# Attention phase: waits for the query-row tiles and head transposes that share one PSUM bank

A Trainium2 kernel in raw Bass, reviewed for correctness before it was run.

## The reference

~~~python
import numpy as np
import jax
import jax.numpy as jnp
def _softmax(x, axis=-1):
    return jax.nn.softmax(x, axis=axis)
def _gelu(x):
    return jax.nn.gelu(x, approximate=True)
def _silu(x):
    return jax.nn.silu(x)
def _sigmoid(x):
    return jax.nn.sigmoid(x)
def _layernorm(x, axis=-1, eps=1e-05):
    m = jnp.mean(x, axis=axis, keepdims=True)
    v = jnp.var(x, axis=axis, keepdims=True)
    return (x - m) / jnp.sqrt(v + eps)
def _scatter_add(tgt, idx, src, axis=0):
    return tgt.at[idx].add(src)
def _segment_sum(src, seg, n):
    return jax.ops.segment_sum(src, seg, n)
kernel_name = 'mk_hybrid_d1_jaxref_r8_a56867'
def setup_inputs(seed: int=0):
    np.random.seed(seed)
    _w = jnp.asarray
    def _L0_attn_a_setup():
        import jax, jax.numpy as jnp
        import numpy as np
        key = jax.random.key(seed)
        k1, k2, k3, k4 = jax.random.split(key, 4)
        batch, n_channels, t = (4, 256, 256)
        n_blocks, block_size, ks = (128, 64, 16)
        n_block_row = n_channels // block_size
        x = jax.random.normal(k1, (batch, n_channels, t), dtype=jnp.float32)
        block_values = jax.random.normal(k2, (n_blocks, block_size, block_size, ks), dtype=jnp.float32) * 0.05
        cols = jax.random.randint(k3, (n_blocks,), 0, n_block_row, dtype=jnp.int32)
        rows = jax.random.randint(k4, (n_blocks,), 0, n_block_row, dtype=jnp.int32)
        return {'x': x, 'block_values': block_values, 'cols': cols, 'rows': rows}
    _L0_attn_a_in = _L0_attn_a_setup()
    def _L0_attn_b_setup():
        import jax, jax.numpy as jnp
        import numpy as np
        B, T, D_MODEL = (2, 256, 256)
        N_HEADS, N_KV_HEADS, HEAD_DIM = (16, 4, 128)
        N_REP = N_HEADS // N_KV_HEADS
        EPS = 1e-06
        def _qknorm(t, scale):
            norm = jax.lax.rsqrt(jnp.mean(t * t, axis=-1, keepdims=True) + EPS)
            return t * norm * scale
        key = jax.random.key(seed)
        ks = jax.random.split(key, 5)
        return {'x': jax.random.normal(ks[0], (B, T, D_MODEL), dtype=jnp.float32), 'Wq': jax.random.normal(ks[1], (N_HEADS * HEAD_DIM, D_MODEL), dtype=jnp.float32) * 0.02, 'Wk': jax.random.normal(ks[2], (N_KV_HEADS * HEAD_DIM, D_MODEL), dtype=jnp.float32) * 0.02, 'Wv': jax.random.normal(ks[3], (N_KV_HEADS * HEAD_DIM, D_MODEL), dtype=jnp.float32) * 0.02, 'Wo': jax.random.normal(ks[4], (D_MODEL, N_HEADS * HEAD_DIM), dtype=jnp.float32) * 0.02, 'q_scale': jnp.ones((HEAD_DIM,), dtype=jnp.float32), 'k_scale': jnp.ones((HEAD_DIM,), dtype=jnp.float32)}
    _L0_attn_b_in = _L0_attn_b_setup()
    def _L0_ffn_setup():
        import jax, jax.numpy as jnp
        import numpy as np
        from jax import lax
        H = 256
        I = 176
        E = 16
        TOP_K = 6
        IS = 2 * I
        def _swiglu(x, w13_, w2_):
            gu = x @ w13_.T
            g, u = jnp.split(gu, 2, axis=-1)
            return jax.nn.silu(g) * u @ w2_.T
        key = jax.random.key(seed)
        ks = jax.random.split(key, 6)
        return {'hidden_states': jax.random.normal(ks[0], (1, 256, H), jnp.float32), 'gate_w': jax.random.normal(ks[1], (E, H), jnp.float32) * 0.02, 'w13': jax.random.normal(ks[2], (E, 2 * I, H), jnp.float32) * 0.02, 'w2': jax.random.normal(ks[3], (E, H, I), jnp.float32) * 0.02, 'sw13': jax.random.normal(ks[4], (2 * IS, H), jnp.float32) * 0.02, 'sw2': jax.random.normal(ks[5], (H, IS), jnp.float32) * 0.02}
    _L0_ffn_in = _L0_ffn_setup()
    _d = {'L0_attn_a_x': _L0_attn_a_in['x'], 'L0_attn_a_block_values': _L0_attn_a_in['block_values'], 'L0_attn_a_cols': _L0_attn_a_in['cols'], 'L0_attn_a_rows': _L0_attn_a_in['rows'], 'L0_attn_b_Wq': _L0_attn_b_in['Wq'], 'L0_attn_b_Wk': _L0_attn_b_in['Wk'], 'L0_attn_b_Wv': _L0_attn_b_in['Wv'], 'L0_attn_b_Wo': _L0_attn_b_in['Wo'], 'L0_attn_b_q_scale': _L0_attn_b_in['q_scale'], 'L0_attn_b_k_scale': _L0_attn_b_in['k_scale'], 'L0_ffn_gate_w': _L0_ffn_in['gate_w'], 'L0_ffn_w13': _L0_ffn_in['w13'], 'L0_ffn_w2': _L0_ffn_in['w2'], 'L0_ffn_sw13': _L0_ffn_in['sw13'], 'L0_ffn_sw2': _L0_ffn_in['sw2']}
    _x0 = _d['L0_attn_a_x']
    _d['L0_attn_a_x'] = jax.random.normal(jax.random.fold_in(jax.random.key(seed), 1), (2, 512, 256), dtype=_x0.dtype)
    del _x0
    return _d
def reference(L0_attn_a_x, L0_attn_a_block_values, L0_attn_a_cols, L0_attn_a_rows, L0_attn_b_Wq, L0_attn_b_Wk, L0_attn_b_Wv, L0_attn_b_Wo, L0_attn_b_q_scale, L0_attn_b_k_scale, L0_ffn_gate_w, L0_ffn_w13, L0_ffn_w2, L0_ffn_sw13, L0_ffn_sw2):
    def _L0_attn_a_ref(x, block_values, cols, rows):
        import jax, jax.numpy as jnp
        import numpy as np
        batch, n_channels, t = x.shape
        n_blocks, bs, _, ks = block_values.shape
        n_block_row = -(-n_channels // bs)
        pad = n_block_row * bs - n_channels
        if pad > 0:
            x = jnp.pad(x, ((0, 0), (0, pad), (0, 0)))
        xb = x.reshape(batch, n_block_row, bs, t)
        x_unfold = xb[:, cols].reshape(batch, n_blocks * bs, t)
        W = block_values.reshape(n_blocks * bs, bs, ks)
        o = jax.lax.conv_general_dilated(x_unfold, W, window_strides=(1,), padding=[(ks - 1, 0)], dimension_numbers=('NCH', 'OIH', 'NCH'), feature_group_count=n_blocks)
        o = o.reshape(batch, n_blocks, bs, t)
        y = jnp.zeros((batch, n_block_row, bs, t), o.dtype).at[:, rows].add(o)
        y = y.reshape(batch, n_block_row * bs, t)
        return y[:, :n_channels, :]
    def _L0_attn_b_ref(x, Wq, Wk, Wv, Wo, q_scale, k_scale):
        import jax, jax.numpy as jnp
        import numpy as np
        B, T, D_MODEL = (2, 256, 256)
        N_HEADS, N_KV_HEADS, HEAD_DIM = (16, 4, 128)
        N_REP = N_HEADS // N_KV_HEADS
        EPS = 1e-06
        def _qknorm(t, scale):
            norm = jax.lax.rsqrt(jnp.mean(t * t, axis=-1, keepdims=True) + EPS)
            return t * norm * scale
        b, t, _ = x.shape
        q = (x @ Wq.T).reshape(b, t, N_HEADS, HEAD_DIM).transpose(0, 2, 1, 3)
        k = (x @ Wk.T).reshape(b, t, N_KV_HEADS, HEAD_DIM).transpose(0, 2, 1, 3)
        v = (x @ Wv.T).reshape(b, t, N_KV_HEADS, HEAD_DIM).transpose(0, 2, 1, 3)
        q = _qknorm(q, q_scale)
        k = _qknorm(k, k_scale)
        k = jnp.repeat(k, N_REP, axis=1)
        v = jnp.repeat(v, N_REP, axis=1)
        scale = 1.0 / np.sqrt(HEAD_DIM).astype(np.float32)
        scores = jnp.einsum('bhtd,bhsd->bhts', q, k) * scale
        causal = jnp.tril(jnp.ones((t, t), dtype=bool))
        scores = jnp.where(causal, scores, jnp.finfo(scores.dtype).min)
        attn = jax.nn.softmax(scores, axis=-1)
        out = jnp.einsum('bhts,bhsd->bhtd', attn, v)
        out = out.transpose(0, 2, 1, 3).reshape(b, t, N_HEADS * HEAD_DIM)
        return out @ Wo.T
    def _L0_ffn_ref(hidden_states, gate_w, w13, w2, sw13, sw2):
        import jax, jax.numpy as jnp
        import numpy as np
        from jax import lax
        H = 256
        I = 176
        E = 16
        TOP_K = 6
        IS = 2 * I
        def _swiglu(x, w13_, w2_):
            gu = x @ w13_.T
            g, u = jnp.split(gu, 2, axis=-1)
            return jax.nn.silu(g) * u @ w2_.T
        B, S, Hd = hidden_states.shape
        x = hidden_states.reshape(-1, Hd)
        T = x.shape[0]
        scores = jax.nn.softmax(x @ gate_w.T, axis=-1)
        topk_w, topk_ids = lax.top_k(scores, TOP_K)
        topk_w = topk_w / (topk_w.sum(-1, keepdims=True) + 1e-20)
        combine = jnp.einsum('tk,tke->te', topk_w, jax.nn.one_hot(topk_ids, E, dtype=topk_w.dtype))
        def body(acc, ew):
            w13_e, w2_e, c_e = ew
            y = _swiglu(x, w13_e, w2_e)
            return (acc + c_e[:, None] * y, None)
        out, _ = lax.scan(body, jnp.zeros_like(x), (w13, w2, combine.T))
        out = out + _swiglu(x, sw13, sw2)
        return out.reshape(B, S, Hd)
    x = L0_attn_a_x
    x = x + _L0_attn_a_ref(_layernorm(x, axis=-1), L0_attn_a_block_values, L0_attn_a_cols, L0_attn_a_rows)
    x = x + _L0_ffn_ref(_layernorm(x, axis=-1), L0_ffn_gate_w, L0_ffn_w13, L0_ffn_w2, L0_ffn_sw13, L0_ffn_sw2)
    x = x + _L0_attn_b_ref(_layernorm(x, axis=-1), L0_attn_b_Wq, L0_attn_b_Wk, L0_attn_b_Wv, L0_attn_b_Wo, L0_attn_b_q_scale, L0_attn_b_k_scale)
    x = x + _L0_ffn_ref(_layernorm(x, axis=-1), L0_ffn_gate_w, L0_ffn_w13, L0_ffn_w2, L0_ffn_sw13, L0_ffn_sw2)
    return x
_drawn_inputs = setup_inputs
def setup_inputs(seed=0):
    import zlib
    import numpy as np
    out = dict(_drawn_inputs(seed))
    spreads = {'L0_attn_b_q_scale': (1.0, 0.6), 'L0_attn_b_k_scale': (1.0, 0.6)}
    factors = {'L0_attn_b_Wq': 8.0,
     'L0_attn_b_Wk': 8.0,
     'L0_attn_b_Wv': 6.618,
     'L0_attn_b_Wo': 6.627,
     'L0_ffn_gate_w': 8.0,
     'L0_ffn_w13': 8.0,
     'L0_ffn_w2': 8.0,
     'L0_ffn_sw13': 8.0,
     'L0_ffn_sw2': 8.0}
    for name, (base, spread) in spreads.items():
        noise = np.random.default_rng([zlib.crc32(name.encode()), seed]).standard_normal(out[name].shape)
        drawn = base * np.exp(spread * noise) if base else spread * noise
        out[name] = jnp.asarray(drawn.astype(out[name].dtype))
    for name, factor in factors.items():
        out[name] = (out[name] * factor).astype(out[name].dtype)
    return out
~~~

## The kernel before

This version failed with a data race:

~~~text
PsumBankConflict: PSUM bank conflict (core 0): PE WRITE(bank3) and the earlier Activation READ(bank3) both use PSUM bank 3, partitions 0-31, and nothing orders them: the earlier instruction is Activation instruction #351 and engine PE is only synchronized with Activation instructions through #350. Two engines may not access one 2048-byte PSUM bank within the same 32-partition quadrant at the same time, reads included and whether or not their bytes overlap (here partitions 0-127 on Activation and 0-127 on PE): the bank is one single-ported RAM per partition and the hardware does not arbitrate. On trn2 the NEFF runs to completion and NRT reports TRAINIUM_NC_ERROR_TYPE_PSUM_COLLISION (NRT_EXEC_COMPLETED_WITH_ERR, code 1004), a colliding read can return corrupted data and a colliding Activation or DVE write is mostly dropped; measured for every pairing of a PE write, an Activation read or write and a DVE read or write in one block, clean across quadrants and across banks. Order the two with a semaphore wait, or put them on different banks. (neuron-cc's scheduler fences such pairs, in a pass concourse does not run; Tile serializes the accesses to each PSUM bank.)
Prior Instruction I-884 : ACT Activation wait:S[at_q_ready]>=R[Activation_tmp_881] out=[dt.float32@at_q_rows_set+1536:[[4096, 128], [1, 512]]] in=[dt.float32@bank3_set:[[512, 128], [1, 512]], 0, 1, 0] func=ActivationFunctionType.Copy  update:S[at_q_rows_done]++1
[cut]
~~~

Parts that the change does not touch are left out, as marked.

~~~python
from contextlib import ExitStack
import concourse.bass as bass
from concourse import mybir
F32 = mybir.dt.float32
F32R = mybir.dt.float32r
BF16 = mybir.dt.bfloat16
I32 = mybir.dt.int32
ALU = mybir.AluOpType
ACT = mybir.ActivationFunctionType
AX_X = mybir.AxisListType.X
P = 128
B, C, D = 2, 512, 256
NT = B * C // P
GC = C // P
KH = D // P
NBLK, BS, KS = 128, 64, 16
NCB = C // BS
NST = KS // 2
XPITCH = 272
NPE, ND = 5, 3
OB, DB, RING = 8, 8, 6
NE, EI, TOPK = 16, 176, 6
NRT = NE * EI // P
SI = 2 * EI
SHARED = (SI - 2 * P, P, P)
NSH = len(SHARED)
NTILE = NSH + NRT
HALF = B * C // 2
HT = NT // 2
NH, NKV, HD = 16, 4, 128
REP = NH // NKV
NU = B * REP
NQ = C // P
POFF = [P * (j * (j + 1) // 2) for j in range(NQ + 1)]
TOFF = [P * sum(NQ - i for i in range(k)) for k in range(NQ + 1)]
FIRST_COLS = 2 * SHARED[0] + NE
FIRST_W2 = KH * FIRST_COLS
LN_EPS = 1e-5
QK_EPS = 1e-6
MASKED = -1e30
# ... lines 41 to 73 left out
def layernorm_engines(tag, factors, banks, fillers, added, ctx, nc, cm, pm, ps):
    sb = lambda n, s, d: ctx.enter_context(nc.sbuf_tensor(f"{tag}_{n}", s, d))
# ... lines 76 to 116 left out
def conv_phase(nc, cm, pm, ps, ins, following, prefetch, first_weights):
    with ExitStack() as ctx:
        sb = lambda n, s, d: ctx.enter_context(nc.sbuf_tensor(f"cv_{n}", s, d))
        NW = NCB * NCB
        CHUNK = OB * P
        DROW = ND * BS
        NDC = NBLK // DB
# ... lines 124 to 130 left out
        NLOW = NW // 4
# ... lines 132 to 162 left out
        X = pm["X"]
        EARLY, WARM = 11, 16
        BANKS = 4
        SB = BS // OB
        LAST_ORDER = (2, 3, 0, 1)
        APART = 3
        ZEROED = 4
        LOW_PAIRS = [(c, r) for c in range(NCB // 2) for r in range(GC // 2)]
        FIRST_BLOCKS = 14
        BANK_BLOCKS = ((5,) * 8, (5,) * 8, (6, 6, 6, 6, 6, 4, 0, 0))
        PACE = (0, 0, 2, 2, 4, 4, 6, 8)
        LAST_PACE = (0, 0, 2, 2, 4, 4, 4, 8)
        def pair_index(c, row):
            return c * (NCB // 2) + row + (c >= NCB // 2) * (NW // 4) + (row >= NCB // 2) * (NLOW - NCB // 2)
        def slot_of(st):
            return st % 2 if st <= NPE else st - NPE + 1
        def row_part(x, r):
            return x.rearrange("p (c i) f -> p c i f", c=NCB // 2)[:, :, 2 * r:2 * r + 2, :]
# ... lines 181 to 306 left out
        def vector(v):
# ... lines 308 to 408 left out
            for i in range(2, FIRST_BLOCKS):
                add_block(i, pairs if i < DB else more)
            done, pairs = FIRST_BLOCKS, more
            for st in range(2, NPE):
                for q in range(SB):
                    low_banks(st, range(q, q + 1))
                    end = done + BANK_BLOCKS[st - 2][q]
                    edge = -(-done // DB) * DB
                    more = load_pairs(edge // DB) if edge < end else pairs
                    for i in range(done, end):
                        add_block(i, pairs if i < edge else more)
                    done, pairs = end, more
            for r in range(GC // 2):
# ... lines 422 to 430 left out
        def tensor(t):
# ... lines 432 to 450 left out
            def products(st, c, r, half=None, last=False, apart=False):
                w, tap = pair_index(c, 2 * r), st * 2
                batch = slice(0, B) if half is None else slice(half, half + 1)
                bank = ps[APART][:, 0:D] if apart else ps[4 + r][:, batch.start * D:batch.stop * D]
                hi, lo = (x[:, c, batch, bass.ds(tap, D)] for x in (xc_hi, xc_lo))
                w_hi, w_lo = (x[slot_of(st)][:, w:w + 2, :].rearrange("p c o -> p (c o)") for x in (ws_hi, ws_lo))
# ... lines 457 to 460 left out
            def high_products(st):
                for c in range(NCB):
                    for r in range(GC):
                        if c >= NCB // 2 or r >= GC // 2:
                            w, e = pair_index(c, 2 * r), st - NPE
                            if st < NPE:
                                sums = full[st % 2][:, w - NLOW:w - NLOW + 2, :]
                            else:
                                sums = acc[:, e, w:w + 2, :]
                            for x in (xc_hi, xc_lo):
# ... lines 471 to 535 left out
            for st in range(2, NPE):
                sum_and_convolve(st, LAST_PACE if st == NPE - 1 else PACE)
            convolve_last_banks()
            convolve_added()
# ... lines 540 to 564 left out
def ffn_phase(nc, cm, pm, ps, ins, tag, factors, turn_banks, unfinished, prefetched, following, qkv, first_weights, ended, closing, out):
    with ExitStack() as ctx:
        sb = lambda n, s, d: ctx.enter_context(nc.sbuf_tensor(f"{tag}_{n}", s, d))
        xt_hi, xt_lo, xt_hi_done, xt_done, ln = layernorm_engines(tag, factors, [ps[i] for i in turn_banks], 0 if unfinished["turned"] else 2, unfinished["added"],
                                                               ctx, nc, cm, pm, ps)
        WC = KH * 2 * P
# ... lines 571 to 581 left out
        table = pm["spare"]
        qkv_raw = sb("qkv_raw", [P, KH * (REP + 2) * HD], F32) if qkv is not None else None
        lmax, lsh, lexp = sb("lmax", [P, NT], F32), sb("lsh", [P, NT, NE], F32), sb("lexp", [P, NT, NE], F32)
        lsum, lrec = sb("lsum", [P, NT], F32), sb("lrec", [P, NT], F32)
        NEP = NE + 2
# ... lines 587 to 597 left out
        LOGITS, TOKEN_WEIGHTS = 0, 1
        LOGITS_COPIED, EXPONENTS = 0, 3
        SHIFTED = 2
        w_in = [cm(f"{tag}_w_in{i}") for i in range(2)]
        X = pm["X"]
# ... lines 603 to 605 left out
        A, LAST = NTILE - 2, NTILE - 1
        def in_set(x, k):
            blocks = x.rearrange("p (a b c) -> p a b c", a=2, b=2)
            return blocks[:, :, k] if closing[0] == (0, 2) else blocks[:, k]
        def sync(sp):
            def load(m, slot, w13, w2, rows):
# ... lines 612 to 637 left out
        def gate_up_weights(m, slot, rows, gu, k):
            out_rows = rows
            if isinstance(m, int) and m == 0:
                first = k * FIRST_COLS + gu * (rows + NE)
                out_rows = rows + NE if gu == 0 else rows
            else:
                first = (k * 2 + gu) * rows
            if isinstance(m, int) and m == 0:
                return out_rows, [first_weights[part][:, first:first + out_rows] for part in ("hi", "lo")]
            return out_rows, [x[slot][:, first:first + out_rows] for x in (w_hi, w_lo)]
        def columns_of(m, rows):
            return FIRST_W2 if isinstance(m, int) and m == 0 else KH * 2 * rows
        def columns(part):
            return (slice(0, HALF), 0) if part is None else (slice(part * HALF // 2, (part + 1) * HALF // 2), part)
        def raw_views(m, slot, rows):
            if isinstance(m, int) and m == 0:
# ... lines 654 to 739 left out
        def gpsimd(g):
# ... lines 741 to 756 left out
            def scale_set(n, half, st, part=None):
# ... lines 758 to 760 left out
                if part is None:
                    dst, src = (x[half][:].rearrange("p (a c) -> p a c", a=2) for x in (scaled, act))
                else:
                    dst, src, gates = scaled[half][:, cols], act[half][:, cols], gates[:, part]
                g.tensor_tensor(dst, src, gates, ALU.mult).then_inc(s["scaled_done"], 1)
# ... lines 766 to 817 left out
        def vector(v):
# ... lines 819 to 861 left out
            def hidden(n, half, rows, routed, part=None):
                cols, k = columns(part)
                if routed:
                    v.wait_ge(s["scaled_done"], n - (2 * NSH - 1) + k)
                    src = scaled
                else:
                    v.wait_ge(s["act_done"], n + 1)
                    src = act
# ... lines 870 to 916 left out
            if following is not None:
                following["normalize"](v, 0)
            else:
                for q in (2, 3):
                    add_tokens(v, q)
# ... lines 922 to 1047 left out
def attention_phase(nc, cm, pm, ps, ins, factors, unfinished, qkv, following, prefetch, first_weights, ended):
    with ExitStack() as ctx:
        sb = lambda n, s, d: ctx.enter_context(nc.sbuf_tensor(f"at_{n}", s, d))
        xt_hi, xt_lo, xt_hi_done, xt_done, ln = layernorm_engines("at", factors, [ps[i] for i in (4, 6, 5, 7)], 3, unfinished["added"], ctx, nc, cm, pm,
                                                               ps)
        GW = (REP + 2) * HD
# ... lines 1054 to 1073 left out
        s = {n: cm(f"at_{n}") for n in (
            "scale_in", "scale_ready", "o_in", "acc_free", "wo_hi_done", "wo_lo_done", "kv_ready", "ksum_done", "ksum_eps_done", "krs_done", "kn_done", "kt_ready",
            "kt_hi_done", "kt_lo_done", "v_hi_done", "v_lo_done", "q_ready", "q_rows_done", "qsq_done", "qt_ready",
            "qt_hi_done", "qt_lo_done", "qk_eps_ready", "qrs_done", "s_ready", "max_done", "bias_done", "exp_done", "rec_done",
            "prob_done", "pt_ready", "pt_hi_done", "pt_lo_done", "o_ready", "ot_hi_done", "ot_lo_done", "y_ready")}
        s.update(qkv["s"])
        X = pm["X"]
        S_BANK = ((0, 0), (0, P), (1, 0), (2, 0))
        AHEAD = NQ + 1
        HALVES = [HD >> i for i in range(1, HD.bit_length())]
        QSQ_STEPS = 2 + len(HALVES)
        Q_BANK, T_BANK, O_BANK = 3, 4, 7
        Y_BANKS = {False: (4, 5, 6, 7), True: (3, 0, 6, 7)}
        KV_BANK = (0, 1, 2, 3)
        FIRST_KV_BANK, FIRST_KT_BANK, FIRST_Q_BANK = (0, 1, 4, 5), (2, 7), (3, 2, 6, 3)
        T_CUTS = (0, TOFF[1], TOFF[2], TOFF[4])
        def opening(g):
            return isinstance(g, int) and g == 0
        def kv_bank(g, q):
            return ps[FIRST_KV_BANK[q] if opening(g) else KV_BANK[q]]
        def kt_bank(g, b):
            return ps[FIRST_KT_BANK[b] if opening(g) else b]
        def tile_at(k):
            n = AHEAD + k
            return n, n // NQ % B, n % NQ
        def has_tile(k, last):
            return k < NU and not (last and k + AHEAD >= B * NQ)
        def steps_of(k):
            return (k if k < NU else None, k - 1 if 1 <= k <= NU else None, k - 2 if 2 <= k <= NU else None,
                    k + 1 if k + 1 < NU else None)
        def sync(sp):
            ended(sp)
# ... lines 1106 to 1115 left out
        def scalar(a):
# ... lines 1117 to 1131 left out
            def copy_rows(g, n, b, j, bank=Q_BANK):
                a.wait_ge(s["q_ready"], g * B * NQ + (n + 1))
                a.activation(q_rows[:, b, j, :], ps[bank][:], ACT.Copy).then_inc(s["q_rows_done"], 1)
            def query(g, u):
                a.wait_ge(s["qt_ready"], g * NU + (u + 1))
# ... lines 1137 to 1147 left out
            def group_steps(g, ks, last):
                for k in ks:
                    score, turn, value, ahead = steps_of(k)
                    if score is not None:
                        sl = score % 2
                        for j in reversed(range(NQ)):
                            if k <= 1 and j == 1:
                                query(g, ahead)
                            if j % 2:
                                a.wait_ge(s["bias_done"], g * 2 * NU + (2 * score + (NQ - j + 1) // 2))
# ... lines 1158 to 1163 left out
                    if opening(g) and k == 0:
                        round_keys(g, 1)
                    if ahead is not None and k > 1:
                        query(g, ahead)
                    if k == NU and not last:
                        square_keys(g + 1, (0, 1))
# ... lines 1170 to 1188 left out
            def group(g, last):
                group_steps(g, range(1, NU + 1), last)
                if not last:
                    square_keys(g + 1, (2, 3))
                else:
                    first_weights["round"](a)
                output(g, NU - 1)
# ... lines 1196 to 1218 left out
        def gpsimd(p):
# ... lines 1220 to 1225 left out
            def query_factors(g, n, b, j):
                n = g * B * NQ + n
                p.wait_ge(s["q_rows_done"], n + 1)
                if not isinstance(n, int) or n >= 1:
                    p.wait_ge(s["qrs_done"], n)
# ... lines 1231 to 1293 left out
        def vector(v):
# ... lines 1295 to 1342 left out
            def maxima(g, u, tiles):
                sl = u % 2
                for j in tiles:
                    bank, col = S_BANK[j]
                    v.wait_ge(s["s_ready"], g * NU * NQ + (NQ * u + (NQ if j < 2 else NQ - j)))
                    v.tensor_reduce(smax[:, sl, j:j + 1], ps[bank][:, col:col + P * (j + 1)], AX_X, ALU.max)\
                     .then_inc(s["max_done"], 1)
# ... lines 1350 to 1353 left out
                 .then_inc(s["bias_done"], 1)
            def probabilities(g, u, tiles=range(NQ)):
                sl = u % 2
                if 0 in tiles:
                    v.wait_ge(s["exp_done"], g * NU * NQ + NQ * (u + 1))
                    v.reciprocal(rrec[:, sl, :], rsum[:, sl, :]).then_inc(s["rec_done"], 1)
                    v.wait_ge(s["rec_done"], g * NU + (u + 1))
                for j in tiles:
                    pj = prob[:, sl, POFF[j]:POFF[j + 1]]
                    v.tensor_scalar(pj, pj, rrec[:, sl, j:j + 1], None, ALU.mult).then_inc(s["prob_done"], 1)
            def group_steps(g, ks, pending):
                for k in ks:
                    score, turn, value, ahead = steps_of(k)
                    first = opening(g) and k == 0
                    second = opening(g) and k == 1
                    if value is not None:
                        transposed_low(g, value, (0,))
                    if score is not None:
                        maxima(g, score, (3, 2))
                    if first:
                        normal_keys(g, 1)
                    if k == 1:
                        probabilities(g, 0, (2, 3))
                    if value is not None:
                        transposed_low(g, value, (1,))
                    if score is not None:
                        maxima(g, score, (1, 0))
                    if value is not None:
                        transposed_low(g, value, (2,))
                    if first:
                        values_low(g, 1)
                    if second:
                        keys_low(g, 1)
                    if pending and k == 1:
                        add_output(v, g - 1, 3)
                    if k <= 1:
                        query_low(g, ahead)
                    if k == 0:
                        probabilities(g, 0, (0, 1))
                    elif score is not None:
                        probabilities(g, score)
                    if ahead is not None and k > 1:
                        query_low(g, ahead)
                    if value is not None:
                        output_low(g, value)
            def group(g, last):
                group_steps(g, range(2, NU + 1), False)
                if not last:
                    key_sums(g + 1, 0)
                transposed_low(g, NU - 1, (0, 1, 2))
                if not last:
                    key_sums(g + 1, 1)
                output_low(g, NU - 1)
                if not last:
                    keys_and_values(g + 1)
                for q in range(2):
                    add_output(v, g, q, last)
                if not last:
                    open_group(g + 1)
                if last:
                    v.wait_ge(s["acc_free"], g * 4 + 6)
                    following["statistics"](v, range(HT))
                    following["variances"](v, 0)
                add_output(v, g, 2, last)
                if not last:
                    group_steps(g + 1, (0, 1), True)
                else:
                    v.wait_ge(s["acc_free"], g * 4 + 7)
                    following["statistics"](v, range(HT, NT - 2))
                    following["variances"](v, 1)
                    following["normalize"](v, 0)
                    following["normalize"](v, 1)
            unfinished["finish"](v, ln["low_half"])
            v.wait_ge(s["scale_in"], 32)
            v.tensor_tensor(kq_scale[:], scales[:, 0:1], scales[:, 1:2], ALU.mult).then_inc(s["scale_ready"], 1)
            v.sem_inc(s["acc_free"], 4)
            key_sums(0, 0)
            ln["low_half"](v, 1)
            normal_keys(0, 0)
            values_low(0, 0)
            query_low(0, 0)
            keys_low(0, 0)
            key_sums(0, 1)
            group_steps(0, (0, 1), False)
            with v.Fori(0, NKV - 1) as g:
                v.wait_ge(s["acc_free"], g * 4 + 4)
                group(g, False)
            v.wait_ge(s["acc_free"], 4 * NKV)
            group(NKV - 1, True)
        def tensor(t):
            def triple(dst, lhs, rhs, start, stop, in_opened_bank=False):
                (lh, ll), (rh, rl) = lhs, rhs
                for q, (l, r) in enumerate(((lh, rh), (ll, rh), (lh, rl))):
                    m = t.matmul(dst, l, r, start=start and q == 0, stop=stop and q == 2,
                                 skip_group_check=in_opened_bank)
                return m
            def keys_and_values(g, banks):
                for q in banks:
                    for j in range(2):
                        tok = slice((2 * q + j) * P, (2 * q + j + 1) * P)
                        for k in range(KH):
                            m = triple(kv_bank(g, q)[:, j * 2 * HD:(j + 1) * 2 * HD],
                                       (xt_hi[:, k, tok], xt_lo[:, k, tok]),
                                       (wkv_hi[:, k, :], wkv_lo[:, k, :]), k == 0, k == KH - 1)
                    m.then_inc(s["kv_ready"], 1)
            def first_keys_and_values(banks, ready, between=None):
                def products(q, k, pairs, first, last):
                    steps = [(j, x, w) for j in range(2) for x, w in pairs]
                    for n, (j, x, w) in enumerate(steps):
                        tok = slice((2 * q + j) * P, (2 * q + j + 1) * P)
                        m = t.matmul(kv_bank(0, q)[:, j * 2 * HD:(j + 1) * 2 * HD], x[:, k, tok], w[:, k, :],
                                     start=first and n == 0, stop=last and n == len(steps) - 1,
                                     skip_group_check=True)
                    return m
                for k in range(KH):
                    t.wait_ge(xt_hi_done, ready + k + 1)
                    for q in banks:
                        products(q, k, ((xt_hi, wkv_hi), (xt_hi, wkv_lo)), k == 0, False)
                if between is not None:
                    between()
                for k in range(KH):
                    t.wait_ge(xt_done, ready + k + 1)
                    for q in banks:
                        m = products(q, k, ((xt_lo, wkv_hi),), False, k == KH - 1)
                        if k == KH - 1:
                            m.then_inc(s["kv_ready"], 1)
            def first_rows(tiles, low):
                for j in tiles:
                    tok = slice(j * P, (j + 1) * P)
                    steps = [(k, xt_lo, wq_hi) for k in range(KH)] if low else \
                            [(k, xt_hi, w) for k in range(KH) for w in (wq_hi, wq_lo)]
                    for n, (k, x, w) in enumerate(steps):
                        m = t.matmul(ps[FIRST_Q_BANK[j]][:], x[:, k, tok], w[:, k, :], start=not low and n == 0,
                                     stop=low and n == len(steps) - 1, skip_group_check=True)
                    if low:
                        m.then_inc(s["q_ready"], 1)
            def query_rows(b, j, bank=Q_BANK):
                tok = slice(b * C + j * P, b * C + (j + 1) * P)
                for k in range(KH):
                    m = triple(ps[bank][:], (xt_hi[:, k, tok], xt_lo[:, k, tok]),
                               (wq_hi[:, k, :], wq_lo[:, k, :]), k == 0, k == KH - 1)
                m.then_inc(s["q_ready"], 1)
            def rows_ahead(g, k):
                n, b, j = tile_at(k)
                t.wait_ge(s["qt_lo_done"], g * NU + min(k + 2, NU))
                if n == B * NQ:
                    t.wait_ge(s["wq_lo_done"], g + 2)
                query_rows(b, j)
            def turn_query(g, u, ready=None):
                b, h = divmod(u, REP)
                t.wait_ge(s["q_rows_done"], g * B * NQ + (AHEAD + u - 1 if ready is None else ready))
                for j in range(NQ):
                    m = t.transpose(ps[Q_BANK][:, j * P:(j + 1) * P], q_rows[:, b, j, h * HD:(h + 1) * HD], pm["ident"][:])
                m.then_inc(s["qt_ready"], 1)
            def turn_keys(g, b):
                if opening(g):
                    t.wait_ge(s["kn_done"], NQ * (b + 1))
                else:
                    t.wait_ge(s["v_lo_done"], g * 4 + (2 + b))
                for j in range(NQ):
                    m = t.transpose(kt_bank(g, b)[:, j * P:(j + 1) * P], kn[:, b * NQ + j, :], pm["ident"][:])
                m.then_inc(s["kt_ready"], 1)
            def open_group(g):
                for b in range(B):
                    turn_keys(g, b)
                t.wait_ge(s["v_lo_done"], g * 4 + 4)
                turn_query(g, 0)
            def group_steps(g, ks, last, pending=False):
                def scores(u):
                    b, sl = u // REP, u % 2
                    def open_bank(dst, mask):
                        t.matmul(dst, pm["ident_b"][:], mask, start=True, stop=False, skip_group_check=True)
                    def diagonal(j):
                        bank, col = S_BANK[j]
                        return ps[bank][:, col + j * P:col + (j + 1) * P]
                    if u >= 1:
                        t.wait_ge(s["exp_done"], g * NU * NQ + (NQ * (u - 1) + 1))
                    open_bank(diagonal(3), pm["causal"][:])
                    t.wait_ge(s["qt_lo_done"], g * NU + (u + 1))
                    for j in reversed(range(NQ)):
                        bank, col = S_BANK[j]
                        if j == 2:
                            open_bank(diagonal(2), pm["causal"][:])
                            if u >= 1:
                                t.wait_ge(s["exp_done"], g * NU * NQ + NQ * u)
                            open_bank(ps[S_BANK[0][0]][:].rearrange("p (a c) -> p a c", a=2)[:, :, 0:P],
                                      pm["causal"][:].unsqueeze(1).to_broadcast([P, 2, P]))
                        q = slice(j * P, (j + 1) * P)
                        n = P * (j + 1)
                        triple(ps[bank][:, col:col + n], (qt_hi[:, sl, q], qt_lo[:, sl, q]),
                               (kt_hi[:, b, 0:n], kt_lo[:, b, 0:n]), False, True, True).then_inc(s["s_ready"], 1)
                def transposes(u):
                    sl = u % 2
                    t.wait_ge(s["prob_done"], g * NU * NQ + NQ * (u + 1))
                    for i in range(NQ):
                        bank = T_BANK + min(i, 2)
                        if u >= 1 and i < 3:
                            t.wait_ge(s["pt_lo_done"], g * 3 * NU + (3 * (u - 1) + i + 1))
                        base = TOFF[i] - T_CUTS[min(i, 2)]
                        for j in range(i, NQ):
                            c = base + (j - i) * P
                            p0 = POFF[j] + i * P
                            m = t.transpose(ps[bank][:, c:c + P], prob[:, sl, p0:p0 + P], pm["ident"][:])
                        if i != 2:
                            m.then_inc(s["pt_ready"], 1)
                def values(u):
                    b, sl = u // REP, u % 2
                    if u >= 1:
                        t.wait_ge(s["ot_lo_done"], g * NU + u)
                    for i in range(NQ):
                        if i < 3:
                            t.wait_ge(s["pt_lo_done"], g * 3 * NU + (3 * u + i + 1))
                        src = slice(TOFF[i], TOFF[i + 1])
                        m = triple(ps[O_BANK][:, i * P:C], (v_hi[:, b * NQ + i, :], v_lo[:, b * NQ + i, :]),
                                   (pt_hi[:, sl, src], pt_lo[:, sl, src]), i == 0, i == NQ - 1)
                    m.then_inc(s["o_ready"], 1)
                for k in ks:
                    score, turn, value, ahead = steps_of(k)
                    if score is not None:
                        scores(score)
                    if ahead is not None:
                        turn_query(g, ahead)
                    if pending:
                        project(g - 1, 3, tiles=(k,))
                    elif k == 0:
                        turn_keys(g, 1)
                        keep_busy(t, pm, ps[T_BANK + 2], 2)
                    if k == NU - 1 and last:
                        t.wait_ge(s["wo_lo_done"], g * 2 + 2)
                        t.wait_ge(s["qt_lo_done"], g * NU + NU)
                    if k >= NU - 1 and last:
                        project(g, 0, last, (k - (NU - 1),))
                    if k == 1:
                        t.wait_ge(s["acc_free"], g * 4 + 3)
                        t.wait_ge(s["v_lo_done"], g * 4 + 4)
                    if k == 2:
                        t.wait_ge(s["acc_free"], g * 4 + 4)
                        t.wait_ge(s["kt_lo_done"], g * B + B)
                    if k == NU and not last:
                        t.wait_ge(s["exp_done"], g * NU * NQ + NU * NQ)
                        t.wait_ge(s["wkv_lo_done"], g + 2)
                        keys_and_values(g + 1, (0, 1, 2))
                    if value is not None:
                        values(value)
                    if turn is not None:
                        transposes(turn)
                    if has_tile(k, last):
                        rows_ahead(g, k)
                if NU in ks:
                    if not last:
                        t.wait_ge(s["q_rows_done"], g * B * NQ + (AHEAD + NU))
                        keys_and_values(g + 1, (3,))
                    else:
                        t.wait_ge(s["exp_done"], g * NU * NQ + NU * NQ)
                        project(g, 1, last, (0,))
                    values(NU - 1)
                    if last:
                        project(g, 1, last, (1,))
            def project(g, q, last=False, tiles=(0, 1)):
                b, j0 = divmod(2 * q, NQ)
                t.wait_ge(s["ot_lo_done"], g * NU + (REP * (b + 1)))
                for j in tiles:
                    tok = slice((j0 + j) * P, (j0 + j + 1) * P)
                    for h in range(REP):
                        m = triple(ps[Y_BANKS[last][q]][:, j * D:(j + 1) * D],
                                   (ot_hi[:, b * REP + h, tok], ot_lo[:, b * REP + h, tok]),
                                   (wo_hi[:, h, :], wo_lo[:, h, :]), h == 0, h == REP - 1)
                if 1 in tiles:
                    m.then_inc(s["y_ready"], 1)
            def group(g, last):
                group_steps(g, range(2, NU + 1), last)
                t.wait_ge(s["wo_lo_done"], g * 2 + 2)
                t.wait_ge(s["pt_lo_done"], g * 3 * NU + 3 * NU)
                if last:
                    project(g, 2, last)
                    project(g, 3, last)
                else:
                    project(g, 0)
                    project(g, 1)
                    open_group(g + 1)
                    project(g, 2)
                    t.wait_ge(s["kt_lo_done"], g * B + 2 * B)
                    group_steps(g + 1, (0, 1), False, pending=True)
            ln["tensor"](t, 0)
            t.wait_ge(s["wkv_lo_done"], 1)
            t.wait_ge(s["wq_lo_done"], 1)
            first_keys_and_values((0, 1), 0, lambda: first_rows((0, 1), False))
            first_rows((0, 1), True)
            ln["tensor"](t, 1)
            query_rows(0, 2, FIRST_Q_BANK[2])
            t.wait_ge(s["q_rows_done"], 1)
            query_rows(0, 3, FIRST_Q_BANK[3])
            first_keys_and_values((2,), KH)
            turn_query(0, 0, NQ)
            t.wait_ge(s["q_rows_done"], 2)
            turn_keys(0, 0)
            first_keys_and_values((3,), KH)
            t.wait_ge(s["qt_lo_done"], 1)
            query_rows(1, 0)
            t.wait_ge(s["v_lo_done"], 2)
            t.wait_ge(s["kt_lo_done"], 1)
            group_steps(0, (0, 1), False)
            with t.Fori(0, NKV - 1) as g:
                group(g, False)
            group(NKV - 1, True)
    def ended_attention(e):
        e.wait_ge(s["y_ready"], 4 * NKV)
    def added(t):
        t.wait_ge(s["acc_free"], 4 * NKV + 4)
    return dict(finish=last_output, added=added, turned=False), ended_attention, (sync, scalar, gpsimd, vector, tensor)
def build(nc, ins, out):
    with ExitStack() as ctx:
        cm = lambda n: ctx.enter_context(nc.semaphore(n))
        sb = lambda n, s, d: ctx.enter_context(nc.sbuf_tensor(n, s, d))
        ps = [ctx.enter_context(nc.psum_tensor(f"bank{i}", [P, 512], F32)) for i in range(8)]
        pm = {
            "X": sb("X", [P, NT, D], F32),
            "xn": sb("xn", [P, NT, D], F32),
            "ident": sb("ident", [P, P], F32),
            "ident_b": sb("ident_b", [P, P], BF16),
            "causal": sb("causal", [P, P], BF16),
            "zeros": sb("zeros", [P, B * D], BF16),
            "ones": sb("ones", [P, 1], F32),
            "stats": sb("stats", [P, NT, 6], F32),
            "moments": sb("moments", [P, NT, 2], F32),
            "var_eps": sb("var_eps", [P, NT], F32),
            "rstd": sb("rstd", [P, NT], F32),
            "first_w": sb("first_w", [P, FIRST_W2 + D], F32),
            "spare": sb("spare", [P, 1], F32),
            "first_hi": sb("first_hi", [P, FIRST_W2], F32R),
            "first_lo": sb("first_lo", [P, FIRST_W2], F32R),
            "minus_half": sb("minus_half", [P, B * NCB], F32),
            "held": sb("held", [P, 4 * KH * REP * HD], F32R),
        }
        qkv = attention_weights(cm, pm)
        natural = tuple(range(NT))
        lower_rows_first = tuple(b * GC + r for pair in ((2, 3), (0, 1)) for b in range(B) for r in pair)
        half = slice(0, HT)
        factors = [layernorm_factors(tag, cm, pm, order, parts) for tag, order, parts in (
            ("f1", lower_rows_first, (half, slice(HT, NT, 2), slice(HT + 1, HT + 2), slice(HT + 3, NT))),
            ("at", natural, (half, slice(HT, NT))),
            ("f2", natural, (half, slice(HT, NT - 2), slice(NT - 2, NT))))]
        first_in = cm("first_in")
        def first_ffn(sp):
            rows = SHARED[0]
            sp.dma_start(pm["first_w"][:, 0:FIRST_W2], ins["sw13_0"]).then_inc(first_in, 16)
            sp.dma_start(pm["first_w"][0:rows, FIRST_W2:FIRST_W2 + D], ins["sw2"][0:rows, :]).then_inc(first_in, 16)
        prefetch = [(first_ffn, lambda e: e.wait_ge(first_in, 32)),
                    (first_ffn, lambda e: e.wait_ge(first_in, 64))]
        first = [first_ffn_weights(tag, cm, pm, prefetch[i][1]) for i, tag in enumerate(("f1", "f2"))]
        rest, ended, conv = conv_phase(nc, cm, pm, ps, ins, factors[0], prefetch[0], first[0])
        rest, ended, ffn1 = ffn_phase(nc, cm, pm, ps, ins, "f1", factors[0], (6, 7, 4, 5), rest, prefetch[0],
                                      factors[1], qkv, first[0], ended, ((0, 2), (1, 3)), None)
        rest, ended, attention = attention_phase(nc, cm, pm, ps, ins, factors[1], rest, qkv, factors[2], prefetch[1],
                                                 first[1], ended)
        rest, ended, ffn2 = ffn_phase(nc, cm, pm, ps, ins, "f2", factors[2], (4, 5, 6, 7), rest, prefetch[1],
                                      None, None, first[1], ended, ((0, 1), (2, 3)), out)
        block = ctx.enter_context(nc.Block())
        @block.sync
        def _(sp):
            conv[0](sp)
            ffn1[0](sp)
            attention[0](sp)
            ffn2[0](sp)
        @block.scalar
        def _(a):
            conv[1](a)
# ... lines 1721 to 1741 left out
def kernel(**inputs):
# ... lines 1743 to 1776 left out
    for name, value in layouts.items():
        value = np.ascontiguousarray(value)
        arrays[f"in_{name}"] = value
        ins[name] = nc.dram_tensor(f"in_{name}", value.shape, mybir.dt.from_np(value.dtype), kind="ExternalInput").ap()
    out = nc.dram_tensor("out", (B, C, D), F32, kind="ExternalOutput").ap()
# ... lines 1782 to 1784 left out
~~~

## The change

Query rows are projected one tile ahead of use into `Q_BANK`, copied to SBUF by the Activation engine, and transposed per head back into the same bank. The change makes each look-ahead projection wait until every earlier row tile has been copied out. It also caps the row count that a head transpose waits for in the last group, where no tiles of a following group exist. The aim is to order every use of bank 3 without altering the schedule.

~~~diff
--- before.py
+++ after.py
@@ -1495,14 +1495,17 @@
                 m.then_inc(s["q_ready"], 1)
             def rows_ahead(g, k):
                 n, b, j = tile_at(k)
                 t.wait_ge(s["qt_lo_done"], g * NU + min(k + 2, NU))
+                t.wait_ge(s["q_rows_done"], g * B * NQ + n)
                 if n == B * NQ:
                     t.wait_ge(s["wq_lo_done"], g + 2)
                 query_rows(b, j)
-            def turn_query(g, u, ready=None):
+            def turn_query(g, u, ready=None, last=False):
                 b, h = divmod(u, REP)
-                t.wait_ge(s["q_rows_done"], g * B * NQ + (AHEAD + u - 1 if ready is None else ready))
+                if ready is None:
+                    ready = min(AHEAD + u - 1, B * NQ) if last else AHEAD + u - 1
+                t.wait_ge(s["q_rows_done"], g * B * NQ + ready)
                 for j in range(NQ):
                     m = t.transpose(ps[Q_BANK][:, j * P:(j + 1) * P], q_rows[:, b, j, h * HD:(h + 1) * HD], pm["ident"][:])
                 m.then_inc(s["qt_ready"], 1)
             def turn_keys(g, b):
@@ -1571,9 +1574,9 @@
                     score, turn, value, ahead = steps_of(k)
                     if score is not None:
                         scores(score)
                     if ahead is not None:
-                        turn_query(g, ahead)
+                        turn_query(g, ahead, last=last)
                     if pending:
                         project(g - 1, 3, tiles=(k,))
                     elif k == 0:
                         turn_keys(g, 1)
~~~

## The check

The check is the build for the chip, then a run in the instruction-level simulator with its race detector on. The run must end, and the outputs must be finite and agree with the reference within bounds. The ways it can end:

A. it passes
B. a data race: two accesses to the same memory (SBUF, PSUM or DRAM) that nothing orders, a PSUM bank conflict among them
C. a semaphore race: a wait that different increments can meet, or an increment or clear that is not ordered with a wait and can change what the wait sees
D. deadlock or hang: instructions wait on each other for ever, whether the build finds the cycle, the simulator stops, or the run times out
E. NaN or inf turns up in an output or on the way
F. wrong values: finite, but they differ from the reference by more than the check allows
G. a read of memory that was never written or still holds another tile's data, or an access out of bounds
H. the build refuses the kernel: no space, an operand or instruction that the hardware rules do not allow, or a check of the builder such as low-precision accumulation
I. the chip stops the program with an error

## The review, before the run

Constants: B=2, NQ=4, REP=4, NU=8, AHEAD=5, NKV=4, `Q_BANK`=3. Each group has 8 row tiles, 32 in all.

**The reported pair.** The copy in the report writes `at_q_rows_set+1536`, which is b=0, j=3, so tile n=11, made by `rows_ahead(g, 6)`. In steps k=0..6, `turn_query(g, k+1)` runs before `rows_ahead(g, k)` and waits for `q_rows_done >= 8g+5+k`, which covers the previous copy. At k=7 `ahead` is None, so nothing covered tile 11 before tile 12 overwrote bank 3. The new `t.wait_ge(s["q_rows_done"], g * B * NQ + n)` gives 8g+12 there, which is exactly the copy of tile 11. For k≤6 it repeats a value PE already waited for.

**Can the new wait hang?** Only k=7 blocks anew. The copy of tile 11 needs `q_ready >= 8g+12`, incremented by `rows_ahead(g, 6)`. PE had been synchronised through the Activation instruction just before that copy, while no PE wait up to that point depends on the exponentials of unit 7. That fits a copy at the end of step 6, needing nothing PE issues after the wait. The Activation call itself is cut, so this is an inference.

**Last group.** Tiles stop at n=7 (`has_tile` is true for k≤2), so `q_rows_done` ends at 32. The old wait asked `turn_query(3, 5)` for 24+9=33, which could never arrive. With `min(AHEAD + u - 1, B * NQ)`, u=3 waits for 31 and u=4..7 wait for 32. Steps 0 and 1 of group 3 run with last=False and ask for 29 and 30; both are reachable. `rows_ahead(3, 2)` asks for 31, reached when tile 6 is copied.

**Bank 3 in the last group without row tiles between transposes.** `turn_query(5)` at k=4 follows `scores(4)`, which waits for `qt_lo_done >= g * NU + (u + 1)`, so unit 4 has left the bank. The same holds for u=6 and 7. `project(3, 0, True)` writes bank 3 at k=7 after `qt_lo_done >= 32`; the last row copy is covered by the 32 in `turn_query(3, 4)`.

**Group boundary on bank 3.** `keys_and_values(g + 1, (3,))` waits for 8g+13, which is tile 12. `open_group` waits for `v_lo_done` 4 before `turn_query(g+1, 0)`, whose 8g+12 is already met. The first transpose passes `ready=NQ`, so its count is unchanged.

**q_rows reuse.** Tile 8 overwrites b=0 at k=3, after `turn_query(3)` at k=2. Tile 12 overwrites b=1 at k=7, after `turn_query(7)` at k=6. `q_ready` comes from a later PE instruction, so the copies follow the reads.

**Other banks beyond the old stopping point.**
- Banks 0–2: key/value products at k=8 wait for all `exp_done`.
- Banks 4–6: projections follow `pt_lo_done` 24(g+1). `transposes(0)` of the next group follows `acc_free >= g*4+3`.
- Bank 7: `project(g-1, 3)` waits for `ot_lo_done`; `values(0)` follows `acc_free >= g*4+4`. The initial `sem_inc` of 4 makes both counts correct.
- Last group: bank 0 follows all `exp_done`, bank 6 all `pt_lo_done`, bank 7 the full `ot_lo_done`.

**Semaphores and build.** From the visible code and names, `q_rows_done` is incremented only by Activation copies, and values only grow. The added argument and expression use forms already built inside the loop. Operands, shapes and arithmetic are unchanged, so no new uninitialised read or precision loss appears.

**Least trusted place.** The previous run stopped in trip 0 at k=7, so this version's group transition, the last group and the second FFN have not been exercised. The cut Activation and GPSIMD code must stop at tile 7 in the last group, as `has_tile` does on PE. A mismatch there would hang, and a missed edge there would race. The visible counts agree everywhere they can be checked.

Chances: A 0.68, B 0.11, C 0.01, D 0.11, E 0.01, F 0.05, G 0.01, H 0.01, I 0.01.

Forecast: A.

## The result

The version passed the check. It also gave the right result on a Trainium2 chip.

## Why

**Look-ahead projection at step 7.** Step k projects tile n = 5+k into bank 3. For k = 0 to 6, `turn_query(g, ahead, last=last)` runs first in the same step. It waits for `AHEAD + u - 1` with u = k+1, which is 5+k = n copies in the group, so every earlier row tile has already been copied out of the bank.

At k = 7, `ahead` is None and no such wait exists. PE's last wait on this semaphore was 8g+11, at `turn_query(g, 7)` in step 6. `rows_ahead(g, 6)` then wrote tile 11, whose copy raises `q_rows_done` to 8g+12. The old `rows_ahead(g, 7)` waited only for `qt_lo_done`, which covers unit 7's transposes but not that copy.

The failed run fits this. The unordered Activation read was of bank 3, into `at_q_rows_set+1536`, which is b=0, j=3, and its wait value came from a register. PE was synchronized with Activation only through the instruction just before it. The added `t.wait_ge(s["q_rows_done"], g * B * NQ + n)` asks for 8g+12 at this step, and the version passed.

The number is tight on both sides. With n-1 it would ask for 8g+11, already met, and the race would remain. With n+1 it would hang. In PE order the wait stands before `query_rows(b, j)`, whose last product raises `q_ready`; the copy of that same tile needs that `q_ready`. Neither variant was run.

**Last group.** PE makes 5 tiles in the prologue, 2 in the opening steps, 8 in each of three loop trips and 1 at k = 2 of the last group, 32 in all. Uncapped, `turn_query(3, 5)` would ask for 24+5+5-1 = 33. A 33rd copy needs `q_ready` 33, which PE never raises. By this count the earlier version also held a hang, behind the race that stopped its run; that was not run. `min(AHEAD + u - 1, B * NQ)` asks for 31 at u = 3 and 32 from u = 4 on.

The cap must apply only to the last group. In the others, tile 8 is written at k = 3, and `turn_query(g, 5)` writes bank 3 at k = 4. Capped at 8g+8, it would no longer wait for the copy of tile 8. Passing `last=last` keeps that wait. A cap everywhere was not run.

**Transposes after the tiles stop.** At u = 5, 6 and 7 of the last group there is no new row tile, so the danger is the previous unit's transposes. `scores(u)` runs first in each step and waits for `qt_lo_done` at `g * NU + (u + 1)`, which shows that unit has left the bank. `project(3, 0, True)` also writes bank 3. It follows `t.wait_ge(s["qt_lo_done"], g * NU + NU)`, and the final row copy is covered by the 32 waited for at u = 4.

**Group change.** `keys_and_values(g + 1, (3,))` waits for 8g+5+8 = 8g+13, which covers tile 12. `turn_query(g+1, 0)` asks for 8g+12, already met, and `open_group` waits for `v_lo_done` before it.

**Row buffer.** Tile 8 reuses the b=0 rows at k = 3, after `turn_query(g, 3)` at k = 2. Tile 12 reuses the b=1 rows at k = 7, after `turn_query(g, 7)` at k = 6. The copies wait for a later `q_ready`.

**Not settled.** No run separates the two halves of the change. The Activation step order around `copy_rows` is left out, so its place is read from the conflict report and from the pass.

## On a chip

This version also gave the right result on a Trainium2 chip. In general a simulator pass leaves the chip's real timing open, and one correct run does not prove ordering: the Trainium skill's page "PSUM — Partial Sum Buffer" says that colliding accesses are neither arbitrated nor stalled and can damage data even where no error is raised. For this version the ordering argument therefore rests on the waits in the code and the race detector, with the chip run as agreement.

## The review in hindsight

The forecast was right. The deciding step was "at k=7 `ahead` is None, so nothing covered tile 11 before tile 12 overwrote bank 3", followed by the check that the new wait equals 8g+12 there. The last-group count was equally important: it found that the old wait asked for 33 where `q_rows_done` "ends at 32", a second fault that the conflict report does not mention.

Two statements went further than the evidence. "The previous run stopped in trip 0 at k=7" is an inference stated as fact: the report prints no trip. It is likely right, since the missing wait is the same in every trip.

The step from `at_q_rows_set+1536` to tile 11 also passed over prologue tile 3, which has the same b, j and bank. That tile is ruled out by the register-held wait value in the report, and by `turn_query(0, 0, NQ)`, which waits for four copies. Neither gap affects the conclusion.

## What to carry to other kernels

When a bank is shared by two producers that take turns, list every writer and reader for each step, including the steps where one of them is absent. A wait carried by the other producer vanishes with it, as at step 7 here. When a wait is added or capped, count total increments against the largest value waited for in the final trip, and check that a cap meant for that trip does not loosen the others. A race report can end the run early, so a count that can never be reached may sit behind it.
